# A change to a kernel

A Trainium2 kernel in raw Bass. Each change is traced through the code before it is run; then its result is given, and at the end why.

## The reference

~~~python
import numpy as np
import jax
import jax.numpy as jnp
def _softmax(x, axis=-1):
    return jax.nn.softmax(x, axis=axis)
def _gelu(x):
    return jax.nn.gelu(x, approximate=True)
def _silu(x):
    return jax.nn.silu(x)
def _sigmoid(x):
    return jax.nn.sigmoid(x)
def _layernorm(x, axis=-1, eps=1e-5):
    m = jnp.mean(x, axis=axis, keepdims=True)
    v = jnp.var(x, axis=axis, keepdims=True)
    return (x - m) / jnp.sqrt(v + eps)
def _scatter_add(tgt, idx, src, axis=0):
    return tgt.at[idx].add(src)
def _segment_sum(src, seg, n):
    return jax.ops.segment_sum(src, seg, n)
kernel_name = 'mk_conv_seq_d1_conv_nhwc768_1cf10e'
def setup_inputs(seed: int = 0):
    np.random.seed(seed)
    _w = jnp.asarray
    def _rec_inputs():
        import jax
        import jax.numpy as jnp
        _gk = jax.random.key(seed)
        x = -4.65e-05 + 0.9999 * jax.random.normal(jax.random.fold_in(_gk, 1), (1, 256, 256, 768), jnp.float32)
        return x
    x = _rec_inputs()
    def _L0_conv_setup():
        import jax, jax.numpy as jnp
        import numpy as np
        SPARSITY_THRESHOLD = 0.01
        HARD_THRESH_FRAC = 1.0
        def softshrink(x, lam):
            return jnp.where(x > lam, x - lam, jnp.where(x < -lam, x + lam, jnp.zeros_like(x)))
        def compl_mul_add_act(a, b, c):
            tmp = jnp.einsum('bxykis,kiot->stbxyko', a, b)
            real = tmp[0, 0] - tmp[1, 1]
            imag = tmp[1, 0] + tmp[0, 1]
            return jnp.stack([real, imag], axis=-1) + c
        key = jax.random.key(seed)
        k = jax.random.split(key, 5)
        B, H, W, C = (1, 256, 256, 768)
        nb, bs, factor = (8, 96, 1)
        scale = 0.02
        return {'x': jax.random.normal(k[0], (B, H, W, C), dtype=jnp.float32), 'w1': scale * jax.random.normal(k[1], (nb, bs, bs * factor, 2), dtype=jnp.float32), 'b1': scale * jax.random.normal(k[2], (nb, bs * factor, 2), dtype=jnp.float32), 'w2': scale * jax.random.normal(k[3], (nb, bs * factor, bs, 2), dtype=jnp.float32), 'b2': scale * jax.random.normal(k[4], (nb, bs, 2), dtype=jnp.float32)}
    _L0_conv_all = _L0_conv_setup()
    _L0_conv_in = {k: v for k, v in _L0_conv_all.items() if k in ('w1', 'b1', 'w2', 'b2', )}
    del _L0_conv_all
    return {
        "x": x,
        "L0_conv_w1": _L0_conv_in["w1"],
        "L0_conv_b1": _L0_conv_in["b1"],
        "L0_conv_w2": _L0_conv_in["w2"],
        "L0_conv_b2": _L0_conv_in["b2"],
    }
def reference(x, L0_conv_w1, L0_conv_b1, L0_conv_w2, L0_conv_b2):
    import jax
    import jax.numpy as jnp
    def _L0_conv_ref(x, w1, b1, w2, b2):
        import jax, jax.numpy as jnp
        import numpy as np
        SPARSITY_THRESHOLD = 0.01
        HARD_THRESH_FRAC = 1.0
        def softshrink(x, lam):
            return jnp.where(x > lam, x - lam, jnp.where(x < -lam, x + lam, jnp.zeros_like(x)))
        def compl_mul_add_act(a, b, c):
            tmp = jnp.einsum('bxykis,kiot->stbxyko', a, b)
            real = tmp[0, 0] - tmp[1, 1]
            imag = tmp[1, 0] + tmp[0, 1]
            return jnp.stack([real, imag], axis=-1) + c
        bias = x
        dtype = x.dtype
        B, H, W, C = x.shape
        nb, bs = (w1.shape[0], w1.shape[1])
        total_modes = H // 2 + 1
        kept_modes = int(total_modes * HARD_THRESH_FRAC)
        lo = total_modes - kept_modes
        hi = min(total_modes + kept_modes, H)
        xf = jnp.fft.rfft2(x.astype(jnp.float32), axes=(1, 2), norm='ortho')
        xf = xf.reshape(B, H, W // 2 + 1, nb, bs)
        xs = jnp.stack([xf.real, xf.imag], axis=-1)
        sub = xs[:, lo:hi, :kept_modes]
        o1 = jax.nn.relu(compl_mul_add_act(sub, w1, b1))
        o2 = jnp.zeros_like(xs).at[:, lo:hi, :kept_modes].set(compl_mul_add_act(o1, w2, b2))
        o2 = softshrink(o2, SPARSITY_THRESHOLD)
        xc = (o2[..., 0] + 1j * o2[..., 1]).reshape(B, H, W // 2 + 1, C)
        out = jnp.fft.irfft2(xc, s=(H, W), axes=(1, 2), norm='ortho').astype(dtype)
        return out + bias
    def _gn(v, G=32, eps=1e-5):
        B_, H_, W_, C_ = v.shape
        g = v.reshape(B_, H_, W_, G, C_ // G)
        m = jnp.mean(g, axis=(1, 2, 4), keepdims=True)
        s = jnp.var(g, axis=(1, 2, 4), keepdims=True)
        return ((g - m) / jnp.sqrt(s + eps)).reshape(v.shape)
    def _ln_c(v, eps=1e-6):
        m = jnp.mean(v, axis=-1, keepdims=True)
        s = jnp.var(v, axis=-1, keepdims=True)
        return (v - m) / jnp.sqrt(s + eps)
    def _ln_t(v, eps=1e-5):
        m = jnp.mean(v, axis=-1, keepdims=True)
        s = jnp.var(v, axis=-1, keepdims=True)
        return (v - m) / jnp.sqrt(s + eps)
    def _to_tokens(v):
        B_, H_, W_, C_ = v.shape
        return v.reshape(B_, H_ * W_, C_)
    def _from_tokens(t, like):
        return t.reshape(like.shape)
    x = _L0_conv_ref(x, L0_conv_w1, L0_conv_b1, L0_conv_w2, L0_conv_b2)
    return x
_drawn_inputs = setup_inputs
def setup_inputs(seed=0):
    import zlib
    import numpy as np
    out = dict(_drawn_inputs(seed))
    spreads = {}
    factors = {'L0_conv_b1': 8.0}
    for name, (base, spread) in spreads.items():
        noise = np.random.default_rng([zlib.crc32(name.encode()), seed]).standard_normal(out[name].shape)
        drawn = base * np.exp(spread * noise) if base else spread * noise
        out[name] = jnp.asarray(drawn.astype(out[name].dtype))
    for name, factor in factors.items():
        out[name] = (out[name] * factor).astype(out[name].dtype)
    return out
~~~

## The kernel

This version passes the check below. Parts that the changes do not touch are left out, as marked.

~~~python
from contextlib import ExitStack
import numpy as np
import concourse.bass as bass
from concourse import mybir
ALU = mybir.AluOpType
ACT = mybir.ActivationFunctionType
F32 = mybir.dt.float32
F32R = mybir.dt.float32r
LAMBDA = float(np.float32(0.01))
SIDE = 256
HALF = SIDE // 2
CHANNELS = 768
BLOCK = 96
NBLOCKS = CHANNELS // BLOCK
GROUPS = 4
GC = CHANNELS // GROUPS
PAIR = 2 * GC
KX = HALF + 1
UNITS = GROUPS * KX
STEPS = 2 * UNITS
QUAD = HALF // 2
WUNITS = GROUPS * QUAD
PITCH = HALF * PAIR + 1024
LEAD = 2
LAG = 6
DMA = 16
LOOP_FROM, LOOPS = 12, 27
SP_FROM, SP_LOOPS = 14, 26
class Index:
    def __init__(self, first, reg=None, stride=0):
        self.first, self.reg, self.stride, self.slot = first, reg, stride, first % 2
    def count(self, times=1, plus=0):
        value = times * self.first + plus
        return value if self.reg is None else self.reg * (times * self.stride) + value
    def uses(self, plus, dmas):
        value = dmas * DMA * (self.first // 2 + plus)
        return value if self.reg is None else self.reg * (dmas * DMA * self.stride // 2) + value
    def __add__(self, n):
        return Index(self.first + n, self.reg, self.stride)
    def __sub__(self, n):
        return self + -n
def group_of(unit):
    return unit // KX
def forward_at(g, u, b, reg):
    pos = 2 * u + b + 4 * LEAD
    if g < GROUPS - 1 and pos // 4 < QUAD + LEAD:
        return Index(QUAD * (g + 1) + pos // 4, reg, 2), pos % 4
    return None, 0
def inverse_at(g, u, b, reg):
    pos = 2 * (u - LAG) + b
    if g >= 1 and pos >= 0:
        return Index(QUAD * (g - 1) + pos // 4, reg, 2), pos % 4
    pos += 2 * KX
    if g >= 2 and pos < 4 * QUAD:
        return Index(QUAD * (g - 2) + pos // 4, reg, 2), pos % 4
    return None, 0
def walk(engine, unit, loop_from=LOOP_FROM, loops=LOOPS):
    for g in range(GROUPS):
        last = KX if g < GROUPS - 1 else (4 * QUAD) // 2 + LAG
        for u in range(loop_from):
            unit(g, u, None)
        with engine.Fori(0, loops) as r:
            for u in range(loop_from, loop_from + 4):
                unit(g, u, r)
        for u in range(loop_from + 4 * loops, last):
            unit(g, u, None)
def walk_w(engine, unit, first, start, end, last):
    for k in range(first, start):
        unit(Index(k))
    with engine.Fori(0, (end - start) // 2) as r:
        for k in range(start, start + 2):
            unit(Index(k, r, 2))
    for k in range(end, last):
        unit(Index(k))
def spectral_conv(nc, x, w1, b1, w2, b2, fwd_w, inv_w, fwd_h, inv_h, out):
    s1 = nc.dram_tensor("s1_scratch", (GROUPS, 2, HALF, PITCH), F32, kind="Internal").ap()
    s2 = nc.dram_tensor("s2_scratch", (GROUPS, 2, HALF, PITCH), F32, kind="Internal").ap()
    with ExitStack() as ctx:
        def sb(name, shape, dt=F32):
            return ctx.enter_context(nc.sbuf_tensor(name, shape, dt))
        def ps(name):
            return ctx.enter_context(nc.psum_tensor(name, [128, 512], F32))
        def sem(name):
            return ctx.enter_context(nc.semaphore(name))
# ... lines 85 to 87 left out
        wmov = sb("wmov", [128, 2, 2, 2, PAIR])
        wout = sb("wout", [128, 2, 2, 2, PAIR])
        vmov = sb("vmov", [128, 2, 2, 2, PAIR])
        xr = sb("xr", [128, 2, 2, 2, 2, GC])
        vev = sb("vev", [128, 2, PAIR])
        vw = sb("vw", [128, 2, 2, PAIR])
        vp = sb("vp", [128, 2, 2, 2, GC])
        yt = sb("yt", [128, 2, 2, 2, 2, GC])
# ... lines 96 to 102 left out
        above = sb("above", [128, 2, 2, 2 * BLOCK])
        shrunk = sb("shrunk", [128, 2, 2, 2 * BLOCK])
        shr_hi = sb("shr_hi", [128, 2, 2, 2, 2 * BLOCK], F32R)
        shr_lo = sb("shr_lo", [128, 2, 2, 2, 2 * BLOCK], F32R)
        sout = sb("sout", [128, 2, 2, 2, GC])
        fw = sb("fw", [128, 2, 128])
        iw = sb("iw", [128, 2, 2, 128])
# ... lines 110 to 114 left out
        h_bank = [ps("h_bank0"), ps("h_bank1")]
        l1_bank, l2_bank = ps("l1_bank"), ps("l2_bank")
        ih_bank = [ps("ih_even"), ps("ih_odd")]
        fwd_bank, inv_bank = ps("fwd_bank"), ps("inv_bank")
        wconst_in, hconst_in, mlp_in = sem("wconst_in"), sem("hconst_in"), sem("mlp_in")
        prepared = sem("prepared")
        x_in = [sem("x_in0"), sem("x_in1")]
# ... lines 122 to 125 left out
        fwd_out = sem("fwd_out")
# ... lines 127 to 133 left out
        above_done, shrunk_done = sem("above_done"), sem("shrunk_done")
        shr_hi_done, shr_lo_done = sem("shr_hi_done"), sem("shr_lo_done")
        ih_mm, ih_out = sem("ih_mm"), sem("ih_out")
        s2_put = [sem("s2_put0"), sem("s2_put1")]
        s2_edge = [sem("s2_edge0"), sem("s2_edge1")]
        v_in = [sem("v_in0"), sem("v_in1")]
# ... lines 140 to 142 left out
        vev_done = sem("vev_done")
        vw_done = sem("vw_done")
        vp_done = sem("vp_done")
        yt_rows = sem("yt_rows")
        yt_done = sem("yt_done")
        y_put = [sem("y_put0"), sem("y_put1")]
# ... lines 149 to 151 left out
        def tile_of(scratch, g, t, q):
            return scratch[g, t, q, 0:HALF * PAIR].rearrange("(h c) -> h c", h=HALF)
        def slots_of(scratch, g, t, row):
            return scratch[g, t].rearrange("(o k) c -> k o c", o=2)[:, :, bass.ts(row, PAIR)]
        def local(k):
            return k.count(1, -QUAD * (k.first // QUAD))
        def mirrored(k):
            if k.first % QUAD == 0:
                return HALF // 2
            value = HALF - k.first % QUAD
            return value if k.reg is None else k.reg * -k.stride + value
        def image(a, k, pair, hh):
            g = k.first // QUAD
            row = a[0, HALF * hh:HALF * (hh + 1)][mirrored(k) if pair else local(k)]
            return row.rearrange("(v w) c -> w v c", v=2)[:, :, g * GC:(g + 1) * GC]
        block = ctx.enter_context(nc.Block())
        @block.sync
        def _(sp):
            def load_rows(tile, k, landed):
                for pair in range(2):
                    for hh in range(2):
                        sp.dma_start(tile[:, k.slot, pair, hh], image(x, k, pair, hh)).then_inc(landed[k.slot], DMA)
            def store_s1(k):
                sp.wait_ge(fwd_out, k.count(4, 4))
# ... lines 176 to 188 left out
            def fwd_unit(k):
                if k.first + 3 < WUNITS:
                    for pair in range(2):
                        sp.wait_ge(hfold_done[pair], k.count(1, 2))
                    load_rows(xt, k + 3, x_in)
                if 1 <= k.first < WUNITS + 1:
                    store_s1(k - 1)
            def load_sin(u):
                g = group_of(u.first)
                v = u.first - KX * g
                if v == 0:
                    for s in range(2):
                        sp.wait_ge(s1_put[s], 4 * DMA * QUAD // 2 * (g + 1))
                    sp.wait_ge(s1_edge, 2 * DMA * (g + 1))
                for t in range(2):
                    sp.dma_start(sin[:, u.slot, t], tile_of(s1, g, t, 0 if v < 2 else u.count(1, -1 - KX * g))) \
                        .then_inc(sin_in[u.slot], DMA)
            def store_s2(u):
# ... lines 207 to 217 left out
                sp.dma_start(im_at[65:128], sout[65:128, u.slot, 1].rearrange("p e c -> p (e c)")) \
                    .then_inc(s2_put[u.slot], DMA)
                sp.dma_start(re_at[64:65, 0:GC], sout[64:65, u.slot, 0, 0]).then_inc(s2_edge[u.slot], DMA)
                sp.dma_start(im_at[64:65, GC:], sout[64:65, u.slot, 1, 1]).then_inc(s2_edge[u.slot], DMA)
            def load_vmov(j):
                g = j.first // QUAD
                if j.first % QUAD == 0:
                    for s in range(2):
                        sp.wait_ge(s2_put[s], 2 * DMA * ((KX * (g + 1) + 1 - s) // 2))
                        sp.wait_ge(s2_edge[s], 2 * DMA * (g + 1))
                if j.first >= 2:
                    sp.wait_ge(inv_mm, j.count(4, -4))
                for t in range(2):
                    part = slice(64 * t, 64 * t + 64)
                    sp.dma_start(vmov[part, j.slot, 0], slots_of(s2, g, t, local(j))).then_inc(v_in[j.slot], DMA)
                    if j.first % QUAD:
                        sp.dma_start(vmov[part, j.slot, 1], slots_of(s2, g, 1 - t, local(j) + QUAD)) \
                            .then_inc(v_in[j.slot], DMA)
                    else:
                        sp.dma_start(vmov[part, j.slot, 1, :, 0:GC], slots_of(s2, g, t, QUAD)[:, :, 0:GC]) \
                            .then_inc(v_in[j.slot], DMA)
                        sp.dma_start(vmov[part, j.slot, 1, :, GC:], slots_of(s2, g, 1 - t, QUAD)[:, :, GC:]) \
                            .then_inc(v_edge, DMA)
            def store_y(j):
                sp.wait_ge(yt_done, j.count(1, 1))
                for pair in range(2):
                    for hh in range(2):
                        sp.dma_start(image(out, j, pair, hh), yt[:, j.slot, pair, hh]).then_inc(y_put[j.slot], DMA)
            def inv_unit(j):
                if (j.first + 1) % QUAD and j.first < WUNITS:
                    load_vmov(j + 1)
                if 1 <= j.first < WUNITS + 1:
                    if j.first >= 3:
                        sp.wait_ge(yt_done, j.count(1, -2))
                    load_rows(xr, j - 1, xr_in)
                if j.first >= 3:
                    store_y(j - 3)
            def unit(g, u, reg):
                at = Index(KX * g + u, reg, 4)
                if at.first + 2 < UNITS:
                    sp.wait_ge(sin_lo_done, at.count(2, 2))
                    load_sin(at + 2)
                if 4 <= at.first < UNITS + 4:
                    store_s2(at - 4)
                for b in range(2):
                    k, tile = forward_at(g, u, b, reg)
                    if k and tile == 0:
                        fwd_unit(k)
                    j, tile = inverse_at(g, u, b, reg)
                    if j and tile == 0:
                        inv_unit(j)
                if u == LAG - 1 and g >= 1:
                    load_vmov(Index(QUAD * (g - 1)))
# ... lines 271 to 281 left out
            sp.dma_start(raw_i[:, 0:512], inv_h).then_inc(hconst_in, DMA)
            sp.dma_start(iw[:, :, :, :], inv_w).then_inc(wconst_in, DMA)
            for pair in range(2):
                sp.wait_ge(hfold_done[pair], 1)
            load_rows(xt, Index(2), x_in)
            walk_w(sp, fwd_unit, 0, 2, QUAD - 4, QUAD + LEAD)
            sp.wait_ge(prepared, PREPARED)
            load_sin(Index(0))
            load_sin(Index(1))
            walk(sp, unit, SP_FROM, SP_LOOPS)
            first = WUNITS - QUAD
            load_vmov(Index(first))
            walk_w(sp, inv_unit, first, first + 4, WUNITS - 2, WUNITS + 3)
            for s in range(2):
                sp.wait_ge(y_put[s], 4 * DMA * WUNITS // 2)
        @block.tensor
        def _(pe):
            def forward_h(u, b):
                n = 2 * u.first + b
                if b == 0:
                    pe.wait_ge(sin_lo_done, u.count(2, 2))
                if n >= 2:
                    pe.wait_ge(spec_lo_done, u.count(2, b - 1))
# ... lines 305 to 347 left out
            def inverse_h(u, b):
                v, e = (u - 2, 0) if b else (u - 3, 1)
                if e == 0:
                    pe.wait_ge(shr_lo_done, v.count(2, 2))
                if v.first >= 1:
                    pe.wait_ge(ih_out, v.count(2, e - 1))
                for p, (part, data) in enumerate(((0, shr_hi), (1, shr_hi), (0, shr_lo))):
                    mm = nc.tensor.matmul(ih_bank[e][:, 0:PAIR], ih[:, part, e], data[:, v.slot, e],
                                          start=p == 0, stop=p == 2)
                mm.then_inc(ih_mm, 1)
            def fwd_tile(k, tile):
                if tile == 0:
                    pe.wait_ge(wfold_done, k.count(2, 2))
                if 4 * k.first + tile >= 1:
                    pe.wait_ge(fwd_out, k.count(4, tile))
                nc.tensor.matmul(fwd_bank[:, 0:PAIR], fw[:, tile // 2], wmov[:, k.slot, tile // 2, tile % 2],
                                 start=True, stop=True).then_inc(fwd_mm, 1)
            def inv_tile(j, tile):
                form, o = tile // 2, tile % 2
                if tile == 0:
                    pe.wait_ge(v_in[j.slot], j.uses(1, 4))
                if o:
                    pe.wait_ge(vev_done, j.count(2, form + 1))
                elif 2 * j.first + form >= 1:
                    pe.wait_ge(vw_done, j.count(2, form))
                if form and j.first % QUAD == 0:
                    if o == 0:
                        pe.wait_ge(v_edge, 2 * DMA * (j.first // QUAD + 1))
                    nc.tensor.matmul(inv_bank[:, 0:GC], iw[:, 0, o], vmov[:, j.slot, 1, o, 0:GC],
                                     start=True, stop=True)
                    nc.tensor.matmul(inv_bank[:, GC:PAIR], iw[:, 1, o], vmov[:, j.slot, 1, o, GC:],
                                     start=True, stop=True).then_inc(inv_mm, 1)
                else:
                    nc.tensor.matmul(inv_bank[:, 0:PAIR], iw[:, form, o], vmov[:, j.slot, form, o],
                                     start=True, stop=True).then_inc(inv_mm, 1)
            def unit(g, u, reg):
                at = Index(KX * g + u, reg, 4)
                for b in range(2):
                    n = 2 * at.first + b
                    if n < STEPS:
                        forward_h(at, b)
                    if 1 <= n < STEPS + 1:
                        layer1(at, b)
                    if 5 <= n < STEPS + 5:
                        inverse_h(at, b)
                    k, tile = forward_at(g, u, b, reg)
                    if k and k.first < WUNITS:
                        fwd_tile(k, tile)
                    j, tile = inverse_at(g, u, b, reg)
                    if j:
                        inv_tile(j, tile)
                    if 2 <= n < STEPS + 2:
                        layer2(at, b)
            def fwd_alone(k):
                for tile in range(4):
                    fwd_tile(k, tile)
            def inv_alone(j):
                for tile in range(4):
                    inv_tile(j, tile)
            pe.wait_ge(wconst_in, 2 * DMA)
            walk_w(pe, fwd_alone, 0, 2, QUAD, QUAD + LEAD)
            pe.wait_ge(prepared, PREPARED)
            walk(pe, unit)
            first = WUNITS - QUAD
            walk_w(pe, inv_alone, first, first + 2, WUNITS, WUNITS)
        @block.scalar
        def _(act):
            def fwd_out_tile(k, tile):
                act.wait_ge(fwd_mm, k.count(4, tile + 1))
                if tile == 0 and k.first >= 2:
                    act.wait_ge(s1_put[k.slot], k.uses(0, 4))
                    if k.first % QUAD == 2:
                        act.wait_ge(s1_edge, 2 * DMA * (k.first // QUAD + 1))
                nc.scalar.activation(wout[:, k.slot, tile // 2, tile % 2], fwd_bank[:, 0:PAIR],
                                     ACT.Copy).then_inc(fwd_out, 1)
            def inv_even(j, form):
                act.wait_ge(inv_mm, j.count(4, 2 * form + 1))
                if j.first >= 1:
                    act.wait_ge(vw_done, j.count(2, form - 1))
                nc.scalar.activation(vev[:, form], inv_bank[:, 0:PAIR], ACT.Copy).then_inc(vev_done, 1)
            def split_sin(u, t):
                if t == 0:
                    act.wait_ge(sin_in[u.slot], u.uses(1, 2))
                    if u.first >= 2:
                        act.wait_ge(h_mm, u.count(2, -2))
                nc.scalar.activation(sin_hi[:, u.slot, t], sin[:, u.slot, t], ACT.Copy).then_inc(sin_hi_done, 1)
            def step(u, b):
                n = 2 * u.first + b
                if 3 <= n < STEPS + 3:
                    act.wait_ge(l2_mm, u.count(2, b - 2))
                    if n >= 5:
                        act.wait_ge(shrunk_done, u.count(2, b - 4))
                    nc.scalar.activation(above[:, (n - 3) % 2].rearrange("p e c -> p (e c)"),
                                         l2_bank[:, 0:PAIR], ACT.Relu, bias=minus2l[:, 0:1]).then_inc(above_done, 1)
                if n < STEPS:
                    act.wait_ge(h_mm, u.count(2, b + 1))
                    if n >= 2:
                        act.wait_ge(l1_mm, u.count(2, b - 1))
                    nc.scalar.activation(spec_hi[0:BLOCK, n % 2].rearrange("p t y -> p (t y)"),
                                         h_bank[b][0:BLOCK, :], ACT.Copy).then_inc(spec_hi_done, 1)
                if 6 <= n < STEPS + 6:
                    v = u - 3
                    act.wait_ge(ih_mm, v.count(2, b + 1))
                    if b == 0 and v.first >= 2:
                        act.wait_ge(s2_put[v.slot], v.uses(0, 2))
                        g = group_of(v.first)
                        if 2 <= v.first - KX * g < 4:
                            act.wait_ge(s2_edge[v.slot], 2 * DMA * (g + 1))
                    nc.scalar.activation(sout[:, v.slot, :, b].rearrange("p t (k c) -> p k t c", k=2),
                                         ih_bank[b][:, 0:PAIR].rearrange("p (k t c) -> p k t c", k=2, t=2),
                                         ACT.Copy).then_inc(ih_out, 1)
                if 3 <= n < STEPS + 3:
                    act.wait_ge(shrunk_done, u.count(2, b - 2))
                    v, blk = (u - 1, 0) if b else (u - 2, 1)
                    if blk == 0 and v.first >= 2:
                        act.wait_ge(ih_mm, v.count(2, -2))
                    nc.scalar.activation(shr_hi[:, v.slot, :, blk], shrunk[:, (n - 3) % 2],
                                         ACT.Copy).then_inc(shr_hi_done, 1)
                if 1 <= n < STEPS + 1:
                    act.wait_ge(l1_mm, u.count(2, b))
                    if n >= 3:
                        act.wait_ge(l2_mm, u.count(2, b - 2))
                    nc.scalar.activation(hid_hi[0:BLOCK, (n - 1) % 2].rearrange("p t y -> p (t y)"),
                                         l1_bank[0:BLOCK, :], ACT.Relu).then_inc(hid_hi_done, 1)
                if u.first + 1 < UNITS:
                    split_sin(u + 1, b)
            def unit(g, u, reg):
                for b in range(2):
                    step(Index(KX * g + u, reg, 4), b)
                    k, tile = forward_at(g, u, b, reg)
                    if k and k.first < WUNITS:
                        fwd_out_tile(k, tile)
                    j, tile = inverse_at(g, u, b, reg)
                    if j and tile % 2 == 0:
                        inv_even(j, tile // 2)
            def fwd_alone(k):
                for tile in range(4):
                    fwd_out_tile(k, tile)
            def inv_alone(j):
                for form in range(2):
                    inv_even(j, form)
            walk_w(act, fwd_alone, 0, 4, QUAD, QUAD + LEAD)
            act.wait_ge(prepared, PREPARED)
            for t in range(2):
                split_sin(Index(0), t)
            walk(act, unit)
            first = WUNITS - QUAD
            walk_w(act, inv_alone, first, first + 2, WUNITS, WUNITS)
        def fold_h(eng, vec, k, pair):
            eng.wait_ge(x_in[k.slot], k.uses(1, 4))
            if k.first >= 1:
                eng.wait_ge(pfold_done, k.count(1, 0))
            vec.tensor_tensor(hf[:, pair, 0], xt[:, k.slot, pair, 0], xt[:, k.slot, pair, 1], ALU.add)
            vec.tensor_tensor(hf[:, pair, 1], xt[:, k.slot, pair, 0], xt[:, k.slot, pair, 1],
                              ALU.subtract).then_inc(hfold_done[pair], 1)
        def fold_p(eng, vec, k):
            for pair in range(2):
# ... lines 505 to 517 left out
        def _(dve):
            steps = [0]
            def prep(instruction):
                steps[0] += 1
                instruction.then_inc(prepared, 1)
                dve.wait_ge(prepared, steps[0])
# ... lines 524 to 548 left out
            def fold_w(k, o):
                if o == 0:
                    dve.wait_ge(pfold_done, k.count(1, 1))
                    if k.first >= 2:
                        dve.wait_ge(fwd_mm, k.count(4, -4))
                halves = [pf[:, :, v].rearrange("p f e c -> p f (e c)") for v in range(2)]
                nc.vector.tensor_tensor(wmov[:, k.slot, o], halves[0], halves[1],
                                        ALU.subtract if o else ALU.add).then_inc(wfold_done, 1)
            def fwd_step(k, tile):
                if tile % 2 and k.first + 1 < WUNITS:
                    fold_w(k + 1, tile // 2)
            def split_sin(u, t):
                dve.wait_ge(sin_hi_done, u.count(2, t + 1))
                nc.vector.tensor_tensor(sin_lo[:, u.slot, t], sin[:, u.slot, t], sin_hi[:, u.slot, t].bitcast(F32),
                                        ALU.subtract).then_inc(sin_lo_done, 1)
            def step(u, b):
                n = 2 * u.first + b
                if 3 <= n < STEPS + 3:
                    s = (n - 3) % 2
                    dve.wait_ge(above_done, u.count(2, b - 2))
                    if n >= 5:
                        dve.wait_ge(shr_lo_done, u.count(2, b - 4))
                    nc.vector.scalar_tensor_tensor(shrunk[:, s].rearrange("p e c -> p (e c)"), l2_bank[:, 0:PAIR],
                                                   0.0, above[:, s].rearrange("p e c -> p (e c)"),
                                                   ALU.min, ALU.add).then_inc(shrunk_done, 1)
                if n < STEPS:
                    dve.wait_ge(spec_hi_done, u.count(2, b + 1))
                    nc.vector.tensor_tensor(spec_lo[:, n % 2].rearrange("p t y -> p (t y)"), h_bank[b][0:BLOCK, :],
                                            spec_hi[0:BLOCK, n % 2].rearrange("p t y -> p (t y)").bitcast(F32),
                                            ALU.subtract).then_inc(spec_lo_done, 1)
                if 3 <= n < STEPS + 3:
                    dve.wait_ge(shr_hi_done, u.count(2, b - 2))
                    v, blk = (u - 1, 0) if b else (u - 2, 1)
                    nc.vector.tensor_tensor(shr_lo[:, v.slot, :, blk], shrunk[:, (n - 3) % 2],
                                            shr_hi[:, v.slot, :, blk].bitcast(F32),
                                            ALU.subtract).then_inc(shr_lo_done, 1)
                if u.first + 1 < UNITS:
                    split_sin(u + 1, b)
                if 1 <= n < STEPS + 1:
                    s = (n - 1) % 2
                    dve.wait_ge(hid_hi_done, u.count(2, b))
                    nc.vector.scalar_tensor_tensor(hid_lo[:, s].rearrange("p t y -> p (t y)"), l1_bank[0:BLOCK, :], 0.0,
                                                   hid_hi[0:BLOCK, s].rearrange("p t y -> p (t y)").bitcast(F32),
                                                   ALU.max, ALU.subtract).then_inc(hid_lo_done, 1)
            def unfold_w(j, form):
                dve.wait_ge(vev_done, j.count(2, form + 1))
                dve.wait_ge(inv_mm, j.count(4, 2 * form + 2))
                if form == 0 and j.first >= 1:
                    dve.wait_ge(vp_done, j.count(1, 0))
                nc.vector.tensor_tensor(vw[:, form, 0], vev[:, form], inv_bank[:, 0:PAIR], ALU.add)
                nc.vector.tensor_tensor(vw[:, form, 1], vev[:, form], inv_bank[:, 0:PAIR],
                                        ALU.subtract).then_inc(vw_done, 1)
            def unfold_h(j):
                dve.wait_ge(vp_done, j.count(1, 1))
                if j.first >= 2:
                    dve.wait_ge(y_put[j.slot], j.uses(0, 4))
                for hh in range(2):
                    nc.vector.tensor_tensor(yt[:, j.slot, :, hh], vp[:, :, :, 0], vp[:, :, :, 1],
                                            ALU.subtract if hh else ALU.add).then_inc(yt_rows, 1)
            def add_x(j):
                dve.wait_ge(yt_rows, j.count(2, 2))
                dve.wait_ge(xr_in[j.slot], j.uses(1, 4))
                rows = yt[:, j.slot].rearrange("p a h v c -> p (a h v c)")
                nc.vector.tensor_tensor(rows, rows, xr[:, j.slot].rearrange("p a h v c -> p (a h v c)"),
                                        ALU.add).then_inc(yt_done, 1)
            def inv_step(j, tile):
                if tile % 2 and j.first < WUNITS:
                    unfold_w(j, tile // 2)
                if tile == 2 and 1 <= j.first < WUNITS + 1:
                    unfold_h(j - 1)
                if tile == 0 and j.first >= 2:
                    add_x(j - 2)
            def unit(g, u, reg):
                for b in range(2):
                    step(Index(KX * g + u, reg, 4), b)
                    k, tile = forward_at(g, u, b, reg)
                    if k:
                        fwd_step(k, tile)
                    j, tile = inverse_at(g, u, b, reg)
                    if j:
                        inv_step(j, tile)
            def fwd_alone(k):
                for tile in range(4):
                    fwd_step(k, tile)
                    if tile == 0:
                        fold_h(dve, nc.vector, k + 2, 1)
                fold_p(dve, nc.vector, k + 2)
            def inv_alone(j):
                for tile in range(4):
                    inv_step(j, tile)
# ... lines 639 to 646 left out
            for t in range(2):
                split_sin(Index(0), t)
            walk(dve, unit)
            first = WUNITS - QUAD
            walk_w(dve, inv_alone, first, first + 2, WUNITS, WUNITS + 2)
        @block.gpsimd
        def _(pool):
            def unfold_p(j):
                pool.wait_ge(vw_done, j.count(2, 2))
                if j.first >= 1:
                    pool.wait_ge(yt_rows, j.count(2, 0))
                if j.first % QUAD == 0:
                    for pair in range(2):
                        last = nc.gpsimd.tensor_copy(vp[:, pair].rearrange("p v e c -> p (v e c)"),
                                                     vw[:, pair].rearrange("p v c -> p (v c)"))
                else:
                    c, s = (vw[:, form].rearrange("p v (e c) -> p v e c", e=2) for form in range(2))
                    nc.gpsimd.tensor_tensor(vp[:, 0].rearrange("p v e c -> p (v e c)"),
                                            vw[:, 0].rearrange("p v c -> p (v c)"),
                                            vw[:, 1].rearrange("p v c -> p (v c)"), ALU.add)
                    nc.gpsimd.tensor_tensor(vp[:, 1, :, 0], c[:, :, 0], s[:, :, 0], ALU.subtract)
                    last = nc.gpsimd.tensor_tensor(vp[:, 1, :, 1], s[:, :, 1], c[:, :, 1], ALU.subtract)
                last.then_inc(vp_done, 1)
            def unit(g, u, reg):
                for b in range(2):
                    k, tile = forward_at(g, u, b, reg)
                    if k and tile == 0 and k.first + 2 < WUNITS:
                        for pair in range(2):
                            fold_h(pool, nc.gpsimd, k + 2, pair)
                        fold_p(pool, nc.gpsimd, k + 2)
                    j, tile = inverse_at(g, u, b, reg)
                    if j and tile == 3:
                        unfold_p(j)
            walk_w(pool, lambda k: fold_h(pool, nc.gpsimd, k, 0), 0, 2, QUAD + LEAD, QUAD + LEAD + 2)
            walk(pool, unit)
            first = WUNITS - QUAD
            walk_w(pool, unfold_p, first, first + 2, WUNITS, WUNITS)
PREPARED = 27
def dft_constants():
    def twelve(v):
        m, e = np.frexp(v)
        return np.ldexp(np.rint(m * 4096.0) / 4096.0, e)
    def parts(a):
        hi = twelve(a)
        return np.ascontiguousarray(np.stack([hi, twelve(a - hi)], axis=1).astype(np.float32))
    i = np.arange(HALF)
    scale = 1.0 / np.sqrt(SIDE)
    fwd_w, inv_w = np.zeros((HALF, 2, 128)), np.zeros((128, 2, 2, HALF))
    fwd_h, inv_h = np.zeros((128, 2, 4, HALF)), np.zeros((HALF, 2, 128))
    row = np.arange(128)
    for parity in range(2):
        angle = 2 * np.pi * (np.outer(i, 2 * i + parity) % SIDE) / SIDE
        cos, sin = scale * np.cos(angle), scale * np.sin(angle)
        k = QUAD
        fwd_w[:, parity, :k], fwd_w[:, parity, k:] = cos[:, :k], -sin[:, :k]
        inv_w[:k, 0, parity], inv_w[k:, 0, parity] = 2 * cos[:, :k].T, -2 * sin[:, :k].T
        at = np.where(row > 64, row - 64, row)
        is_cos = (row < 64) | ((row == 64) & (parity == 0))
        c, s = cos[at] * is_cos[:, None], sin[at] * ~is_cos[:, None]
        fwd_h[:, parity, 0], fwd_h[:, parity, 1], fwd_h[:, parity, 2], fwd_h[:, parity, 3] = c + s, c - s, c, -s
        inv_h[:, parity] = (c + s).T
    nyquist = scale * (1.0 - 2.0 * (i % 2))
    fwd_w[:, 0, 64] = nyquist
    inv_w[0, 0, 0], inv_w[64, 0, 0] = scale, nyquist
    inv_w[:, 1] = inv_w[:, 0]
    inv_w[0:64, 1] *= -1.0
    inv_w[64, 1, 0] *= -1.0
    fwd_h, inv_h = parts(fwd_h), parts(inv_h)
    return (fwd_w.astype(np.float32), inv_w.astype(np.float32),
            fwd_h.reshape(128, 2, -1), inv_h.reshape(128, -1))
def kernel(**inputs):
# ... lines 718 to 724 left out
    args = [nc.dram_tensor("in_" + name, a.shape, mybir.dt.from_np(a.dtype), kind="ExternalInput").ap()
            for name, a in arrays.items()]
    out = nc.dram_tensor("out_dram", arrays["x"].shape, F32, kind="ExternalOutput").ap()
# ... lines 728 to 731 left out
~~~

## The check

Each version is built for the chip and then run in the instruction-level simulator with its race detector on. The run must end, and the outputs must be finite and agree with the reference within bounds. A version can fail by a data race, a semaphore race, a deadlock, NaN or inf, wrong values, a read of memory that it has not written, or a refusal by the build. The simulator fills memory that was never written with NaN and refuses most reads of bytes that still belong to an earlier tile.

## Change 1, to the kernel above

~~~diff
--- before.py
+++ after.py
@@ -24,8 +24,10 @@
 LEAD = 2
 LAG = 6
 DMA = 16
-LOOP_FROM, LOOPS = 12, 27
-SP_FROM, SP_LOOPS = 14, 26
+SPAN = 8
+LOOP_FROM, LOOPS = 12, 13
+SP_FROM, SP_LOOPS = 16, 13
+ALONE = WUNITS - QUAD
 class Index:
     def __init__(self, first, reg=None, stride=0):
         self.first, self.reg, self.stride, self.slot = first, reg, stride, first % 2
@@ -44,15 +46,15 @@
 def forward_at(g, u, b, reg):
     pos = 2 * u + b + 4 * LEAD
     if g < GROUPS - 1 and pos // 4 < QUAD + LEAD:
-        return Index(QUAD * (g + 1) + pos // 4, reg, 2), pos % 4
+        return Index(QUAD * (g + 1) + pos // 4, reg, SPAN // 2), pos % 4
     return None, 0
 def inverse_at(g, u, b, reg):
     pos = 2 * (u - LAG) + b
     if g >= 1 and pos >= 0:
-        return Index(QUAD * (g - 1) + pos // 4, reg, 2), pos % 4
+        return Index(QUAD * (g - 1) + pos // 4, reg, SPAN // 2), pos % 4
     pos += 2 * KX
     if g >= 2 and pos < 4 * QUAD:
-        return Index(QUAD * (g - 2) + pos // 4, reg, 2), pos % 4
+        return Index(QUAD * (g - 2) + pos // 4, reg, SPAN // 2), pos % 4
     return None, 0
 def walk(engine, unit, loop_from=LOOP_FROM, loops=LOOPS):
     for g in range(GROUPS):
@@ -60,9 +62,9 @@
         for u in range(loop_from):
             unit(g, u, None)
         with engine.Fori(0, loops) as r:
-            for u in range(loop_from, loop_from + 4):
+            for u in range(loop_from, loop_from + SPAN):
                 unit(g, u, r)
-        for u in range(loop_from + 4 * loops, last):
+        for u in range(loop_from + SPAN * loops, last):
             unit(g, u, None)
 def walk_w(engine, unit, first, start, end, last):
     for k in range(first, start):
@@ -115,7 +117,7 @@
         h_bank = [ps("h_bank0"), ps("h_bank1")]
         l1_bank, l2_bank = ps("l1_bank"), ps("l2_bank")
         ih_bank = [ps("ih_even"), ps("ih_odd")]
-        fwd_bank, inv_bank = ps("fwd_bank"), ps("inv_bank")
+        fwd_beside, inv_beside = ps("fwd_bank"), ps("inv_bank")
         wconst_in, hconst_in, mlp_in = sem("wconst_in"), sem("hconst_in"), sem("mlp_in")
         prepared = sem("prepared")
         x_in = [sem("x_in0"), sem("x_in1")]
@@ -160,6 +162,23 @@
                 return HALF // 2
             value = HALF - k.first % QUAD
             return value if k.reg is None else k.reg * -k.stride + value
+        def fwd_bank(k, tile):
+            return fwd_beside if k.first >= QUAD + LEAD else [fwd_beside, inv_beside, *h_bank][tile]
+        def inv_bank(j, tile):
+            if j.first < ALONE:
+                return inv_beside
+            return [[inv_beside, fwd_beside, *h_bank], [l1_bank, l2_bank, *ih_bank]][j.slot][tile]
+        def vw_of(j):
+            if j.first >= ALONE and j.slot:
+                return [part[:, :, :, :].rearrange("p v e c -> p (v e c)") for part in (above, shrunk)]
+            return [vw[:, form].rearrange("p v c -> p (v c)") for form in range(2)]
+        def vp_of(j):
+            return sout[:, :, :, :, :] if j.first >= ALONE and j.slot else vp[:, :, :, :, :]
+        def store_y(queue, j):
+            queue.wait_ge(yt_done, j.count(1, 1))
+            for pair in range(2):
+                for hh in range(2):
+                    queue.dma_start(image(out, j, pair, hh), yt[:, j.slot, pair, hh]).then_inc(y_put[j.slot], DMA)
         def image(a, k, pair, hh):
             g = k.first // QUAD
             row = a[0, HALF * hh:HALF * (hh + 1)][mirrored(k) if pair else local(k)]
@@ -225,24 +244,22 @@
                     for s in range(2):
                         sp.wait_ge(s2_put[s], 2 * DMA * ((KX * (g + 1) + 1 - s) // 2))
                         sp.wait_ge(s2_edge[s], 2 * DMA * (g + 1))
+                row = local(j)
+                if j.reg is not None:
+                    row = sp.snap(row)
                 if j.first >= 2:
                     sp.wait_ge(inv_mm, j.count(4, -4))
                 for t in range(2):
                     part = slice(64 * t, 64 * t + 64)
-                    sp.dma_start(vmov[part, j.slot, 0], slots_of(s2, g, t, local(j))).then_inc(v_in[j.slot], DMA)
+                    sp.dma_start(vmov[part, j.slot, 0], slots_of(s2, g, t, row)).then_inc(v_in[j.slot], DMA)
                     if j.first % QUAD:
-                        sp.dma_start(vmov[part, j.slot, 1], slots_of(s2, g, 1 - t, local(j) + QUAD)) \
+                        sp.dma_start(vmov[part, j.slot, 1], slots_of(s2, g, 1 - t, row + QUAD)) \
                             .then_inc(v_in[j.slot], DMA)
                     else:
                         sp.dma_start(vmov[part, j.slot, 1, :, 0:GC], slots_of(s2, g, t, QUAD)[:, :, 0:GC]) \
                             .then_inc(v_in[j.slot], DMA)
                         sp.dma_start(vmov[part, j.slot, 1, :, GC:], slots_of(s2, g, 1 - t, QUAD)[:, :, GC:]) \
                             .then_inc(v_edge, DMA)
-            def store_y(j):
-                sp.wait_ge(yt_done, j.count(1, 1))
-                for pair in range(2):
-                    for hh in range(2):
-                        sp.dma_start(image(out, j, pair, hh), yt[:, j.slot, pair, hh]).then_inc(y_put[j.slot], DMA)
             def inv_unit(j):
                 if (j.first + 1) % QUAD and j.first < WUNITS:
                     load_vmov(j + 1)
@@ -250,10 +267,10 @@
                     if j.first >= 3:
                         sp.wait_ge(yt_done, j.count(1, -2))
                     load_rows(xr, j - 1, xr_in)
-                if j.first >= 3:
-                    store_y(j - 3)
+                if 3 <= j.first < ALONE:
+                    store_y(sp, j - 3)
             def unit(g, u, reg):
-                at = Index(KX * g + u, reg, 4)
+                at = Index(KX * g + u, reg, SPAN)
                 if at.first + 2 < UNITS:
                     sp.wait_ge(sin_lo_done, at.count(2, 2))
                     load_sin(at + 2)
@@ -289,9 +306,8 @@
             load_sin(Index(0))
             load_sin(Index(1))
             walk(sp, unit, SP_FROM, SP_LOOPS)
-            first = WUNITS - QUAD
-            load_vmov(Index(first))
-            walk_w(sp, inv_unit, first, first + 4, WUNITS - 2, WUNITS + 3)
+            load_vmov(Index(ALONE))
+            walk_w(sp, inv_unit, ALONE, ALONE + 2, WUNITS - 2, WUNITS + 1)
             for s in range(2):
                 sp.wait_ge(y_put[s], 4 * DMA * WUNITS // 2)
         @block.tensor
@@ -358,30 +374,36 @@
             def fwd_tile(k, tile):
                 if tile == 0:
                     pe.wait_ge(wfold_done, k.count(2, 2))
-                if 4 * k.first + tile >= 1:
+                if k.first >= QUAD + LEAD:
                     pe.wait_ge(fwd_out, k.count(4, tile))
-                nc.tensor.matmul(fwd_bank[:, 0:PAIR], fw[:, tile // 2], wmov[:, k.slot, tile // 2, tile % 2],
+                elif k.first >= 1:
+                    pe.wait_ge(fwd_out, k.count(4, tile - 3))
+                nc.tensor.matmul(fwd_bank(k, tile)[:, 0:PAIR], fw[:, tile // 2], wmov[:, k.slot, tile // 2, tile % 2],
                                  start=True, stop=True).then_inc(fwd_mm, 1)
             def inv_tile(j, tile):
                 form, o = tile // 2, tile % 2
+                bank = inv_bank(j, tile)
                 if tile == 0:
                     pe.wait_ge(v_in[j.slot], j.uses(1, 4))
-                if o:
+                if j.first >= ALONE:
+                    if j.first >= ALONE + 2:
+                        pe.wait_ge(vw_done if o else vev_done, j.count(2, form - 3))
+                elif o:
                     pe.wait_ge(vev_done, j.count(2, form + 1))
                 elif 2 * j.first + form >= 1:
                     pe.wait_ge(vw_done, j.count(2, form))
                 if form and j.first % QUAD == 0:
                     if o == 0:
                         pe.wait_ge(v_edge, 2 * DMA * (j.first // QUAD + 1))
-                    nc.tensor.matmul(inv_bank[:, 0:GC], iw[:, 0, o], vmov[:, j.slot, 1, o, 0:GC],
+                    nc.tensor.matmul(bank[:, 0:GC], iw[:, 0, o], vmov[:, j.slot, 1, o, 0:GC],
                                      start=True, stop=True)
-                    nc.tensor.matmul(inv_bank[:, GC:PAIR], iw[:, 1, o], vmov[:, j.slot, 1, o, GC:],
+                    nc.tensor.matmul(bank[:, GC:PAIR], iw[:, 1, o], vmov[:, j.slot, 1, o, GC:],
                                      start=True, stop=True).then_inc(inv_mm, 1)
                 else:
-                    nc.tensor.matmul(inv_bank[:, 0:PAIR], iw[:, form, o], vmov[:, j.slot, form, o],
+                    nc.tensor.matmul(bank[:, 0:PAIR], iw[:, form, o], vmov[:, j.slot, form, o],
                                      start=True, stop=True).then_inc(inv_mm, 1)
             def unit(g, u, reg):
-                at = Index(KX * g + u, reg, 4)
+                at = Index(KX * g + u, reg, SPAN)
                 for b in range(2):
                     n = 2 * at.first + b
                     if n < STEPS:
@@ -407,9 +429,13 @@
             pe.wait_ge(wconst_in, 2 * DMA)
             walk_w(pe, fwd_alone, 0, 2, QUAD, QUAD + LEAD)
             pe.wait_ge(prepared, PREPARED)
+            pe.wait_ge(fwd_out, 4 * (QUAD + LEAD))
             walk(pe, unit)
-            first = WUNITS - QUAD
-            walk_w(pe, inv_alone, first, first + 2, WUNITS, WUNITS)
+            pe.wait_ge(vw_done, 2 * ALONE)
+            pe.wait_ge(fwd_out, 4 * WUNITS)
+            pe.wait_ge(shrunk_done, STEPS)
+            pe.wait_ge(ih_out, STEPS)
+            walk_w(pe, inv_alone, ALONE, ALONE + 2, WUNITS, WUNITS)
         @block.scalar
         def _(act):
             def fwd_out_tile(k, tile):
@@ -418,13 +444,13 @@
                     act.wait_ge(s1_put[k.slot], k.uses(0, 4))
                     if k.first % QUAD == 2:
                         act.wait_ge(s1_edge, 2 * DMA * (k.first // QUAD + 1))
-                nc.scalar.activation(wout[:, k.slot, tile // 2, tile % 2], fwd_bank[:, 0:PAIR],
+                nc.scalar.activation(wout[:, k.slot, tile // 2, tile % 2], fwd_bank(k, tile)[:, 0:PAIR],
                                      ACT.Copy).then_inc(fwd_out, 1)
             def inv_even(j, form):
                 act.wait_ge(inv_mm, j.count(4, 2 * form + 1))
                 if j.first >= 1:
                     act.wait_ge(vw_done, j.count(2, form - 1))
-                nc.scalar.activation(vev[:, form], inv_bank[:, 0:PAIR], ACT.Copy).then_inc(vev_done, 1)
+                nc.scalar.activation(vev[:, form], inv_bank(j, 2 * form)[:, 0:PAIR], ACT.Copy).then_inc(vev_done, 1)
             def split_sin(u, t):
                 if t == 0:
                     act.wait_ge(sin_in[u.slot], u.uses(1, 2))
@@ -473,7 +499,7 @@
                     split_sin(u + 1, b)
             def unit(g, u, reg):
                 for b in range(2):
-                    step(Index(KX * g + u, reg, 4), b)
+                    step(Index(KX * g + u, reg, SPAN), b)
                     k, tile = forward_at(g, u, b, reg)
                     if k and k.first < WUNITS:
                         fwd_out_tile(k, tile)
@@ -484,15 +510,17 @@
                 for tile in range(4):
                     fwd_out_tile(k, tile)
             def inv_alone(j):
-                for form in range(2):
-                    inv_even(j, form)
+                if j.first < WUNITS:
+                    for form in range(2):
+                        inv_even(j, form)
+                store_y(act, j - 2)
             walk_w(act, fwd_alone, 0, 4, QUAD, QUAD + LEAD)
             act.wait_ge(prepared, PREPARED)
             for t in range(2):
                 split_sin(Index(0), t)
             walk(act, unit)
-            first = WUNITS - QUAD
-            walk_w(act, inv_alone, first, first + 2, WUNITS, WUNITS)
+            store_y(act, Index(ALONE - 3))
+            walk_w(act, inv_alone, ALONE, ALONE + 2, WUNITS, WUNITS + 2)
         def fold_h(eng, vec, k, pair):
             eng.wait_ge(x_in[k.slot], k.uses(1, 4))
             if k.first >= 1:
@@ -594,16 +622,17 @@
                 dve.wait_ge(vev_done, j.count(2, form + 1))
                 dve.wait_ge(inv_mm, j.count(4, 2 * form + 2))
                 if form == 0 and j.first >= 1:
-                    dve.wait_ge(vp_done, j.count(1, 0))
-                nc.vector.tensor_tensor(vw[:, form, 0], vev[:, form], inv_bank[:, 0:PAIR], ALU.add)
-                nc.vector.tensor_tensor(vw[:, form, 1], vev[:, form], inv_bank[:, 0:PAIR],
+                    dve.wait_ge(vp_done, j.count(1, 0 if j.first <= ALONE else -1))
+                odd, to = inv_bank(j, 2 * form + 1), vw_of(j)[form]
+                nc.vector.tensor_tensor(to[:, 0:PAIR], vev[:, form], odd[:, 0:PAIR], ALU.add)
+                nc.vector.tensor_tensor(to[:, PAIR:], vev[:, form], odd[:, 0:PAIR],
                                         ALU.subtract).then_inc(vw_done, 1)
             def unfold_h(j):
                 dve.wait_ge(vp_done, j.count(1, 1))
                 if j.first >= 2:
                     dve.wait_ge(y_put[j.slot], j.uses(0, 4))
                 for hh in range(2):
-                    nc.vector.tensor_tensor(yt[:, j.slot, :, hh], vp[:, :, :, 0], vp[:, :, :, 1],
+                    nc.vector.tensor_tensor(yt[:, j.slot, :, hh], vp_of(j)[:, :, :, 0], vp_of(j)[:, :, :, 1],
                                             ALU.subtract if hh else ALU.add).then_inc(yt_rows, 1)
             def add_x(j):
                 dve.wait_ge(yt_rows, j.count(2, 2))
@@ -620,7 +649,7 @@
                     add_x(j - 2)
             def unit(g, u, reg):
                 for b in range(2):
-                    step(Index(KX * g + u, reg, 4), b)
+                    step(Index(KX * g + u, reg, SPAN), b)
                     k, tile = forward_at(g, u, b, reg)
                     if k:
                         fwd_step(k, tile)
@@ -647,25 +676,22 @@
             for t in range(2):
                 split_sin(Index(0), t)
             walk(dve, unit)
-            first = WUNITS - QUAD
-            walk_w(dve, inv_alone, first, first + 2, WUNITS, WUNITS + 2)
+            walk_w(dve, inv_alone, ALONE, ALONE + 2, WUNITS, WUNITS + 2)
         @block.gpsimd
         def _(pool):
             def unfold_p(j):
                 pool.wait_ge(vw_done, j.count(2, 2))
                 if j.first >= 1:
-                    pool.wait_ge(yt_rows, j.count(2, 0))
+                    pool.wait_ge(yt_rows, j.count(2, 0 if j.first <= ALONE else -2))
+                source, to = vw_of(j), vp_of(j)
                 if j.first % QUAD == 0:
                     for pair in range(2):
-                        last = nc.gpsimd.tensor_copy(vp[:, pair].rearrange("p v e c -> p (v e c)"),
-                                                     vw[:, pair].rearrange("p v c -> p (v c)"))
+                        last = nc.gpsimd.tensor_copy(to[:, pair].rearrange("p v e c -> p (v e c)"), source[pair])
                 else:
-                    c, s = (vw[:, form].rearrange("p v (e c) -> p v e c", e=2) for form in range(2))
-                    nc.gpsimd.tensor_tensor(vp[:, 0].rearrange("p v e c -> p (v e c)"),
-                                            vw[:, 0].rearrange("p v c -> p (v c)"),
-                                            vw[:, 1].rearrange("p v c -> p (v c)"), ALU.add)
-                    nc.gpsimd.tensor_tensor(vp[:, 1, :, 0], c[:, :, 0], s[:, :, 0], ALU.subtract)
-                    last = nc.gpsimd.tensor_tensor(vp[:, 1, :, 1], s[:, :, 1], c[:, :, 1], ALU.subtract)
+                    c, s = (part.rearrange("p (v e c) -> p v e c", v=2, e=2) for part in source)
+                    nc.gpsimd.tensor_tensor(to[:, 0].rearrange("p v e c -> p (v e c)"), *source, ALU.add)
+                    nc.gpsimd.tensor_tensor(to[:, 1, :, 0], c[:, :, 0], s[:, :, 0], ALU.subtract)
+                    last = nc.gpsimd.tensor_tensor(to[:, 1, :, 1], s[:, :, 1], c[:, :, 1], ALU.subtract)
                 last.then_inc(vp_done, 1)
             def unit(g, u, reg):
                 for b in range(2):
@@ -679,8 +705,7 @@
                         unfold_p(j)
             walk_w(pool, lambda k: fold_h(pool, nc.gpsimd, k, 0), 0, 2, QUAD + LEAD, QUAD + LEAD + 2)
             walk(pool, unit)
-            first = WUNITS - QUAD
-            walk_w(pool, unfold_p, first, first + 2, WUNITS, WUNITS)
+            walk_w(pool, unfold_p, ALONE, ALONE + 2, WUNITS, WUNITS)
 PREPARED = 27
 def dft_constants():
     def twelve(v):
~~~

### Trace

1. The hunks in order:
   - Constants: `SPAN = 8`, 13 trips, `SP_FROM` 16, `ALONE` = 256 − 64 = 192.
   - `forward_at`, `inverse_at`, `walk`: strides become 4 and 8.
   - Banks renamed `fwd_beside`, `inv_beside`. New helpers `fwd_bank`, `inv_bank`, `vw_of`, `vp_of`, shared `store_y`.
   - `load_vmov`: row snapped. `inv_unit` stores y only below `ALONE`. The SP tail ends at `WUNITS + 1`.
   - PE: `fwd_tile`, `inv_tile` waits; four waits before the tail, one before `walk`.
   - ACT: bank choice; the tail stores y on its own queue.
   - DVE and Pool: waits in `unfold_w`, `unfold_p` loosened by one unit from 193 on; operands come from the helpers.

2. Loop coverage. For PE, units 12..12+8·13−1 = 115 are looped and 116..last−1 straight; the old end was 12+4·27 = 120. SP: 16+104 = 120; old 14+104 = 118. With last = 129, or 134 for g = 3 (256/2+6), the tail is non-empty. Per trip 8 units are 16 steps, or 4 w-units, so stride `SPAN // 2` = 4 fits; `uses` gives 16·dmas·4//2, two uses per slot per trip, right. Guards such as `pos // 4 < QUAD + LEAD` use first-trip values. Does any flip inside the loop? Forward at u = 119, b = 1: (239+8)//4 = 61 < 66, so looped units stay forward. Inverse at g = 3 up to u = 119: pos = 227 < 256. The second branch needs pos < 0, so u < 6, outside the loop. `at.first + 2 < UNITS` at g = 3, u = 119: 508 < 516. Closed for these guards.

3. Residue guards in looped bodies. `k.first % QUAD == 2` concerns k = 64(g+1)+pos//4. For PE/ACT the first looped u = 12 gives pos = 32, k residue 8; fwd_unit's `store_s1(k-1)` on SP begins at u = 16, residue 10. `load_vmov(j+1)`: j residue from u = 16 is 5 and the last looped is (2·113)//4 = 56, never 63. `fold_h(k+2)` residue reaches 63 at u = 119: k = 61, k+2 = 63, still inside its group. fwd_unit's `k+3`: u = 119, k = 61 appears at tile 0, pos = 244 → u = 118, b = 0. k+3 = 64 would cross a group! But the body's `first` is trip zero: k.first is residue 10..13, so the group is that of k.first while the register reaches 61+3 = 64. In the old SP loop the last u was 117, k up to pos = 240 → u = 116, k = 60, k+3 = 63. This needs following.

4. SP exactly: pos = 2u+b+8, tile 0 when pos % 4 = 0, so u even and b = 0. Looped u = 16,18,20,22 give pos 40,44,48,52, k residue 10,11,12,13. Trip 12 adds 48: residues 58,59,60,61. The u giving 61 is 22+96 = 118. `fwd_unit(k)` calls `load_rows(xt, k + 3, x_in)` with first residue 13+3 = 16 and register 12·4 = 48, total 64. `image` then uses g = first//64, the wrong group for residue 64, and `local(k)` evaluates to 64. The plain row is `a[0, 128*hh:128*hh+128][64]` with columns of group g+1 rather than row 0 of group g+2. `mirrored` gives 128−16−48 = 64, where the straight form gives HALF//2 = 64.

5. Does that change data, given k's group base? For g = 0, k = 64+61 = 125, k+3 = 128 = 64·2. The intended load is unit 128: group 2, local row 0, mirror row 64. The loop form loads group 1 columns 192:384, rows 64 and 64.

   But forward unit residue must be rechecked: `Index(QUAD * (g + 1) + pos // 4)` allows pos//4 up to 65, so after 63 the walk of g continues into the next group's units 0 and 1, consistent with `LEAD` = 2. At g = 0, u = 0, pos = 8 gives k = 66. So k = 125 does load 128, and that load is the only one of unit 128: unit 66 loads 69, unit 125 loads 128. No other line issues it.

6. Old-code check on the same count: old `SP_FROM` 14 looped 14..117, even u up to 116, pos 240, residue 60, load 63. So u = 118 was straight there, and its Index(125)+3 = 128 took the right group. That agrees with the old bound of 26 trips of 4, while the new end of 120 includes u = 118. The count is resolved: the new range is two units too long.

   Is the register's range a build matter? `[local]` = 16 + 4r with r ≤ 12 reaches 64, inside a 128-row slice, so no bound is broken. Mirror 112 − 4r ≥ 64 is inside too. Slot: 80 % 2 = 0 for first 64+16, and 128 % 2 = 0; the same slot and semaphore are used.

7. Effect. `xt` slot 0 receives finite x values, but of channels 192..383, row 64 twice, in place of channels 384..575, rows 0 and 64. Units 128 and, from g = 1, 192 (k = 189+3) are folded as the local-0 units. fold_p is partly left out, yet it reads `hf`, which `fold_h` fills from `xt` only, so its input is wrong. For local 0, pair 0 should carry row 0 (and 128 through `hh`); the DC column of groups 2 and 3 is lost from every forward transform along W. g = 2 gives unit 253+3 = 256, but `k.first + 3 < WUNITS` tests 192+13+3 = 208, so that loop body also issues a load for unit 256, which the straight form suppressed.

8. That extra load: local 64 of group 3, legal addresses, slot 0, `x_in[0]` raised 64 beyond need. The wait `hfold_done ≥ k+2 = 255` says unit 254's fold is done, so the slot is free; nobody reads it. It is harmless apart from a DMA that no printed line waits for.

9. The remaining changes, briefly.
   - Forward banks: `fwd_alone` k waits `fwd_out ≥ 4k + tile − 3`, exactly the previous unit's same tile; four distinct banks. Before `walk`, `4·66` drains `h_bank`. Closes.
   - Tail banks: two sets of four; unit j ≥ 194 even tiles wait `vev_done ≥ 2j+form−3`, that is unit j−2's form done; odd tiles wait `vw_done` likewise. Entry waits cover `inv_beside`, `fwd_beside`, `l2_bank` and `ih_bank`. `h_bank` and `l1_bank` readers precede `shrunk_done` through the layer chain, whose matmuls are partly left out.
   - `vw_of` slots: `vp_done ≥ j−1` means unit j−2 was consumed. `vp_of`: `yt_rows ≥ 2j−2` means unit j−2 was read.
   - `sout` as a `vp` buffer is first written by Pool at 193. The s2 stores read `sout`, and unit 192's `load_vmov` waits for full `s2_put` and `s2_edge` of group 3 before the data that leads there. Closes.
   - ACT `store_y`: unit 189 first, then 190 at j = 192 through 255 at j = 257; SP stores up to 188 at j = 191. Complete.

10. Forecast. The first certain fault is the looped load at SP u = 118, with r = 12, g = 0 and 1: units 128 and 192 take the previous group's columns and row 64 for row 0. Addresses are legal and semaphore counts match, so nothing stops the run. The values are finite and wrong: channels 384 to 767 get the wrong W contribution in every output column, on every schedule. The bank and buffer reuse of the tail closes on its waits. Wrong values are expected.

Verdict before the run: it gives wrong values (chance of passing: 5 in 100).

### Result

The version produced NaN or inf.

~~~text
output 0 (1, 256, 256, 768): relative error nan (under 2e-2 is asked for); farthest at (0, 68, 0, 576): nan for 0.02423727884888649; 2949120 of 50331648 elements are not finite
~~~

## Trying a fix

The message counts 2949120 non-finite elements, with (0, 68, 0, 576) named: group 3. That equals 60 rows of 256 by 192, the second-pair rows of 30 units. On ACT, `walk_w(act, inv_alone, ALONE, ALONE + 2, WUNITS, WUNITS + 2)` loops from 194, so `store_y(act, j - 2)` traces `Index(192, reg, 2)`. `mirrored` sees residue 0 and returns 64 on every trip; rows 126 down to 68, even, and their upper-half twins, are never written. Unit 192 must be stored straight, so the loop must start at `ALONE + 4`; changing `mirrored` would not suit the straight case. Steps 4 to 6 show the same slip in SP's forward loads; `SP_FROM` 14 with 13 trips restores the passing range 14..117 while keeping `SPAN`.

~~~diff
--- before.py
+++ after.py
@@ -27,5 +27,5 @@
 SPAN = 8
 LOOP_FROM, LOOPS = 12, 13
-SP_FROM, SP_LOOPS = 16, 13
+SP_FROM, SP_LOOPS = 14, 13
 ALONE = WUNITS - QUAD
 class Index:
@@ -521,5 +521,5 @@
             walk(act, unit)
             store_y(act, Index(ALONE - 3))
-            walk_w(act, inv_alone, ALONE, ALONE + 2, WUNITS, WUNITS + 2)
+            walk_w(act, inv_alone, ALONE, ALONE + 4, WUNITS, WUNITS + 2)
         def fold_h(eng, vec, k, pair):
             eng.wait_ge(x_in[k.slot], k.uses(1, 4))
~~~

ACT now stores 192 and 193 straight, then 194 to 253 in 30 looped pairs and 254, 255 straight, so each mirrored row follows its unit. SP loops u = 14 to 117, whose largest load residue is 63; units 128 and 192 load straight from their own groups. Waits, counts and instruction order stay as they were. The risk is a wrong finite value that the NaN hid, perhaps resting on left-out lines, or a build limit on the longer straight part; both look small. Chance of passing: 88 in 100.

The patched version passed the check.

The pass confirms that the ACT hunk cures the unwritten rows; no run tested the SP hunk alone (nor was the patched version run on a chip). It gives up no part of the change but SP's loop start of 16. "Waits, counts and instruction order stay" is false: the four loads of unit 256 and their 64 on `x_in[0]` go. "Must start at `ALONE + 4`" is too strict, since `ALONE + 6` also works. The reason given against changing `mirrored` is incomplete: even with its residue test kept for straight units only, looped trip zero would get 128 in place of 64.

## Why change 1 failed

The rule comes from the code: a Python test on `first`, or a group computed from it such as `k.first // QUAD`, is settled once, when the body is emitted, and holds for every trip. Before the change the tail loop started at `first + 4` and stored `j - 3`, so its first looped store was unit 193, and no looped store had residue 0. A chip would be harmed too: the rows stay unwritten, and row 64 ends with another unit's data (not run).

The trace in hindsight. Step 9 went wrong: "190 at j = 192 through 255 at j = 257; SP stores up to 188 at j = 191. Complete." It counted units and assumed that the addresses followed. Step 3 had raised residue guards, but the trace did not apply them to the moved `store_y`. Step 3 also gave Pool's `fold_h(k+2)` the range of SP: Pool loops only to u = 115, so its largest looped k has residue 59 and k+2 has 61, not 63 at u = 119. That slip hides no fault.

The addresses in steps 4 to 6 recount correctly: SP's load for unit 128 gets `first` 80 and `local` 64, with the wrong columns. Step 7 misread what the units are. They are image rows, so its lost "DC column" is wrong: rows 0, 64, 128 and 192 of each of two groups are replaced by other data.

Step 10 leapt from that slip to a failing check without a magnitude. Few input rows are affected, the weights are small, and `out + bias` adds the correct `x`. The NaN result does not measure that error, and no printed run shows whether it alone would exceed 2e-2. Step 10's "The values are finite and wrong" is false: the rows that step 9 took as stored come out as NaN.

To carry over. When a load or store enters a loop, or the loop's offset, start or end changes, evaluate every Python test and quotient on `first` in its address helpers for trip zero, then compute the rows and columns for later trips up to the last; matching unit and semaphore counts do not establish them.
